# A change to a kernel

A Trainium2 kernel in raw Bass. Each change is traced through the code before it is run; then its result is given, and at the end why.

## The inputs

From the reference program:

~~~python
kernel_name = 'mk_perceiver_d1_seqx_r4_e4efa0'
~~~

The reference program's inputs, by name, type and shape:

~~~text
x: float32 [8, 64, 256]
ctx_1024: float32 [8, 1024, 256]
L0_xattn_Wq: float32 [256, 1024]
L0_xattn_Wkv: float32 [256, 2048]
L0_xattn_Wo: float32 [1024, 256]
L0_xattn_ln1_w: float32 [256]
L0_xattn_ln1_b: float32 [256]
L0_xattn_ln2_w: float32 [256]
L0_xattn_ln2_b: float32 [256]
L0_attn_norm_w: float32 [256]
L0_attn_norm_b: float32 [256]
L0_attn_W_in: float32 [256, 1024]
L0_attn_conv_w: float32 [512, 4]
L0_attn_conv_b: float32 [512]
L0_attn_x_proj_w: float32 [512, 33]
L0_attn_dt_w: float32 [512]
L0_attn_dt_b: float32 [512]
L0_attn_A_log: float32 [512, 16]
L0_attn_D: float32 [512]
L0_attn_W_out: float32 [512, 256]
L0_ffn_combine_weights: float32 [2048, 8]
L0_ffn_top_idx: int32 [512, 8]
L0_ffn_W1: float32 [8, 256, 1024]
L0_ffn_b1: float32 [8, 1024]
L0_ffn_W2: float32 [8, 1024, 256]
L0_ffn_b2: float32 [8, 256]
~~~

## The kernel

This version passes the check below. Parts that the changes do not touch are left out, as marked.

~~~python
from contextlib import ExitStack
import concourse.bass as bass
from concourse import mybir
F32 = mybir.dt.float32
F32R = mybir.dt.float32r
BF16 = mybir.dt.bfloat16
I32 = mybir.dt.int32
ALU = mybir.AluOpType
ACT = mybir.ActivationFunctionType
X = mybir.AxisListType.X
ds = bass.ds
P = 128
EPS = 1e-5
def perceiver_kernel(nc, x, ctx_in, Wq, Wkv, Wo, ln1_w, ln1_b, ln2_w, ln2_b,
                     norm_w, norm_b, W_in, conv_w, conv_b, x_proj_w, dt_w, dt_b, A_log, D_skip, W_out,
                     combine_w, top_idx, W1, b1, W2, b2, out):
    B, L, C = x.shape
    S = ctx_in.shape[1]
    INNER = Wq.shape[1]
    DH = 64
    HP = INNER // (2 * DH)
    CK = C // P
    SJ = S // P
    T = B * L
    TT = T // P
    BP = P // L
    DI = conv_w.shape[0]
    DT = DI // P
    TAPS = conv_w.shape[1]
    NS = A_log.shape[1]
    NX = x_proj_w.shape[1]
    E, _, FF = W1.shape
    FT = FF // P
    SC = top_idx.shape[0] // P
    RING = 4
    EG = E // RING
    ROUNDS = T // P
    SCALE = float(DH) ** -0.5
    GT = 4
    MISC = 8
    assert HP == MISC and C == 2 * P and P == 2 * L and SJ == 8 and TT * P == T == 512
    top = ExitStack()
    with top:
        def sem(name):
            return top.enter_context(nc.semaphore(name))
        def sb(stack, name, shape, dt=F32):
            return stack.enter_context(nc.sbuf_tensor(name, shape, dt))
        def row(v):
            return v.rearrange("(a d) -> a d", a=1)
# ... lines 50 to 52 left out
        psum = top.enter_context(nc.psum_tensor("psum", [P, 8, 512], F32))
# ... lines 54 to 107 left out
        def part(*shape):
            size = 1
            for n in shape:
                size *= n
            view = room[:, used[0]:used[0] + size]
            used[0] += size
            return view.rearrange("p (a b) -> p a b", b=shape[-1])
# ... lines 115 to 119 left out
        nwb = part(2, CK)
        a_neg = part(DT, NS)
        idx_rows = part(3, SC * E)
        exp_warm = sb(mam, "exp_warm", [P, 2])
# ... lines 124 to 137 left out
        before = sb(mam, "before", [P, P], BF16)
# ... lines 139 to 148 left out
        mres = sb(mam, "mres", [P, TT, C])
        conv = sb(mam, "conv", [P, DT, T])
        ident_r = sb(mam, "ident_r", [NX, NX], F32R)
        dbc_hi = sb(mam, "dbc_hi", [NX, T], F32R)
# ... lines 153 to 186 left out
        dtx = sb(oper, "dtx", [P, DT, T])
        xc = sb(oper, "xc", [P, DT, T])
        zs = sb(oper, "zs", [P, DT, T])
        oper.close()
# ... lines 191 to 204 left out
        TWO, LG = psum[:, 0:2, :], psum[:, 0:3, :].rearrange("p a n -> p (a n)")[:, 0:S + L]
        TP, PV, OC, MB = [psum[:, 3, :], psum[:, 4, :]], psum[:, 5, 0:C], psum[:, 6, :], psum[:, 7, :]
# ... lines 207 to 222 left out
        s_wo, s_woe = sem("s_wo"), sem("s_woe")
        (m_stat, m_ln, m_xt, m_xte, m_pad, m_xz, m_xze, m_tap, m_conv, m_xc, m_dbc, m_dhi, m_dlo, m_dt0, m_dtu, m_dta,
         m_dts, m_dtx, m_sel, m_aneg, m_b, m_bs, m_c, m_dec, m_z0, m_drv0, m_drv, m_scan, m_rd, m_acc, m_y, m_yo,
         m_x1m, m_out) = (sem("m_" + n) for n in (
             "stat ln xt xte pad xz xze tap conv xc dbc dhi dlo dt0 dtu dta dts dtx sel aneg b bs c dec z0 drv0 drv "
             "scan rd acc y yo x1m out").split())
        r_idx, r_tab, r_oh, r_cnt, r_val, r_pre, r_pos, r_b1, r_b1e = (sem("r_" + n) for n in (
            "idx tab oh cnt val pre pos b1 b1e").split())
        (f_bn, f_stat, f_ln, f_hi_done, f_lo_done, f_hl, f_ct, f_cte, f_pick, f_turn, f_turned, f_cs, f_cse, f_gat, f_gate,
         f_h, f_he, f_o, f_os, f_oh, f_ol, f_sc, f_sce, f_b2, f_b2e, f_shift, f_all, f_fin, f_done) = (sem("f_" + n) for n in (
             "bn stat ln hi lo hl ct cte pick turn turned cs cse gat gate h he o os oh ol sc sce b2 b2e shift all fin done").split())
        def count(b, hp):
            return HP * b + hp + 1
        def back(b, slot, hp, n):
            if hp >= n:
                return b, slot, hp - n
            if isinstance(b, int) and b == 0:
                return None
            return b - 1, 1 - slot, hp - n + HP
        def apart(eng):
            eng.sem_inc(s_apart, 1)
        def misc_count(b, m):
            return MISC * b + m + 1
        def misc_dst(slot, m, hi):
            if m < 4:
                k, a = m // 2, m % 2
                return (qk_hi if hi else qk_lo)[slot][:, k, a * HP // 2:(a + 1) * HP // 2]\
                    .rearrange("p h a l -> p (h a l)")
            h, k = m % 4 // 2, m % 2
            return (kvt_hi if hi else kvt_lo)[slot][:, k, h * 512:(h + 1) * 512]
        first_groups = list(zip(list(range(4, MISC)) + list(range(4)), (7, 2, 0, 1, 3, 4, 5, 6)))
        def half(slot):
            return slice(slot * L, (slot + 1) * L)
        def all_steps(loops, body, drain):
            body(0, 0, True, None)
            with loops.Fori(0, B // 2 - 1) as p:
                body(2 * p + 1, 1, True, None)
                body(2 * p + 2, 0, True, p)
            body(B - 1, 1, False, None)
            drain(B, 0, B // 2 - 1)
        def further_rounds(eng, do_round):
            eng.wait_ge(r_pos, 2)
            longest = eng.value_load(most_i[0:1, 0:1], min_val=0, max_val=T)
            with eng.If(longest > P):
                with eng.Fori(1, ROUNDS) as r:
                    do_round(r)
        block = top.enter_context(nc.Block())
        @block.sync
        def _(sp):
# ... lines 272 to 303 left out
            def load_expert(e, i):
                sp.dma_start(w1[i][:], W1[ds(e, 1)].rearrange("a (k p) n -> p (a k) n", p=P)).then_inc(ld_e[i], 16)
                sp.dma_start(w2[i][:], W2[ds(e, 1)].rearrange("a (k p) n -> p (a k) n", p=P)).then_inc(ld_e[i], 16)
# ... lines 307 to 310 left out
            sp.dma_start(b2_sb[:], b2).then_inc(ld_b2, 16)
            sp.wait_ge(m_conv, DT)
            sp.wait_ge(m_xz, 2 * DT)
            load_expert(0, 0)
            sp.wait_ge(m_scan, NS)
            load_expert(1, 1)
            load_expert(2, 2)
            sp.wait_ge(m_rd, NS)
            load_expert(3, 3)
            for e in range(RING, E):
                sp.wait_ge(f_o, e - RING + 1)
                load_expert(e, e % RING)
            def more_loads(r):
                for e in range(E):
                    sp.wait_ge(f_o, E * r + e - RING + 1)
                    load_expert(e, e % RING)
# ... lines 327 to 332 left out
        def _(pool):
            done = [0]
            def link(ins):
                done[0] += 1
                ins.then_inc(s_pool, 1)
                pool.wait_ge(s_pool, done[0])
# ... lines 339 to 348 left out
            def queries(b):
                pool.wait_ge(s_misc, MISC * (b - 1) + 4)
                apart(pool)
                pool.wait_ge(s_lcur, 3 * b)
                apart(pool)
                for h in range(2):
                    rows = slice(h * DH, (h + 1) * DH)
                    pool.tensor_copy(q_cur[rows, :, h, :], q_t[rows, :, ds(b * L, L)]).then_inc(s_qcur, 1)
                    pool.wait_ge(s_qcur, 2 * b + h + 1)
            def latents(b, slot):
                rows = half(slot)
                flat = x_lat[:].rearrange("p t c -> p (t c)")
                pool.wait_ge(s_klo, b + 1)
                apart(pool)
                pool.tensor_copy(lat_cur[rows], flat[rows, ds((b - slot) * (C // BP), C)]).then_inc(s_lcur, 1)
                pool.wait_ge(s_lcur, 3 * b + 1)
                apart(pool)
                pool.tensor_scalar(cur_hi[rows], lat_cur[rows], 1.0, 0.0, ALU.mult, ALU.add).then_inc(s_lcur, 1)
                pool.wait_ge(s_lcur, 3 * b + 2)
                pool.tensor_tensor(cur_lo[rows], lat_cur[rows], cur_hi[rows].bitcast(F32), ALU.subtract)\
                    .then_inc(s_lcur, 1)
# ... lines 370 to 401 left out
            def body(b, slot, more, pair):
                if more:
                    queries(b + 1)
                    context(b + 1, 1 - slot)
                    latents(b + 1, 1 - slot)
                    pool.wait_ge(s_lcur, 3 * (b + 2))
# ... lines 408 to 425 left out
            pool.tensor_tensor(coef_hl[:, :, :, 1], coef[:], coef_hl[:, :, :, 0].bitcast(F32), ALU.subtract)\
                .then_inc(f_hl, 1)
            for n in range(NS):
                i = n % 2
                if n > 0:
# ... lines 431 to 446 left out
        def _(dve):
            done = [0]
            def link(ins):
                done[0] += 1
                ins.then_inc(s_dve, 1)
                dve.wait_ge(s_dve, done[0])
            def stats(src, st, mv, j_n):
                for j in range(j_n):
                    last = dve.bn_stats(st[:, j, :], src[:, j, :])
                link(last)
                for j in range(j_n):
                    last = dve.bn_aggr(mv[:, j, :], st[:, j, :])
                return last
            def ctx_stats(b, part):
                if part == 0:
                    dve.wait_ge(ld_ctx, 16 * (b + 1))
                for j in range(part * SJ // 2, (part + 1) * SJ // 2):
                    last = dve.bn_stats(cstat[:, j, :], ctx_nat[:, j, :])
                if part == 1:
                    last.then_inc(s_cst, 1)
                    dve.wait_ge(s_cst, b + 1)
                    apart(dve)
                    for j in range(SJ):
                        last = dve.bn_aggr(cmv[:, j, :], cstat[:, j, :])
                    last.then_inc(s_cmv, 1)
            def misc_lo(b, slot, m, turn=None, where=MB):
                dve.wait_ge(s_mhi, misc_count(b, m if turn is None else turn))
                dve.tensor_tensor(misc_dst(slot, m, False), where,
                                  misc_dst(slot, m, True).bitcast(F32), ALU.subtract).then_inc(s_mlo, 1)
            def ctx_scale(b):
                dve.wait_ge(s_csh, b + 1)
                for j in range(SJ):
                    last = dve.tensor_scalar(ctx_nat[:, j, :], ctx_nat[:, j, :], crstd[:, j:j + 1],
                                             cshift[:, j:j + 1], ALU.mult, ALU.add)
                last.then_inc(s_cz, 1)
# ... lines 482 to 501 left out
            def tail_lo(part, now):
                b, slot, hp = now
                u = hp % 2
                high, low, where, t0, t1 = {"A": (s_hA, s_lA, TP[0], 0, 4), "B": (s_hB, s_lB, TP[1], 4, 8),
                                            "C": (s_hC, s_lC, TP[0], 8, 9)}[part]
                dve.wait_ge(high, count(b, hp))
                rows = slice(0, P) if part != "C" else half(slot)
                dve.tensor_tensor(pt_lo[u][rows, t0:t1, :],
                                  where[rows, 0:(t1 - t0) * P].rearrange("p (t m) -> p t m", m=P),
                                  pt_hi[u][rows, t0:t1, :].bitcast(F32), ALU.subtract).then_inc(low, 1)
# ... lines 512 to 541 left out
            def body(b, slot, more, pair):
                for hp in range(HP):
                    step(b, slot, hp, True, more, pair)
            def drain(b, slot, pair):
                step(b, slot, 0, False, False, pair)
                for hp in (1, 2, 3):
                    p3 = back(b, slot, hp, 3)
                    if p3[0] is not b:
                        dve.wait_ge(s_yt, count(p3[0], p3[2]))
                        dve.tensor_copy(y_t[:], OC[:, 0:C].rearrange("p (k m) -> p k m", k=CK)).then_inc(s_yte, 1)
                    if hp == 3:
                        dve.wait_ge(s_wo, pair + 1)
                        dve.tensor_tensor(x1[:, ds(pair, 1), :], x1[:, ds(pair, 1), :], MB[:, 0:C].unsqueeze(1),
                                          ALU.add).then_inc(s_woe, 1)
# ... lines 556 to 582 left out
            for d in range(DT):
                dve.wait_ge(m_tap, d + 1)
                o = conv[:, d, :].rearrange("p (b l) -> p b l", l=L)
                for k in range(1, TAPS):
                    ins = dve.scalar_tensor_tensor(out=o, in0=xpad[:, d, :, k:k + L], scalar=convw[:, d, k:k + 1],
                                                   in1=o, op0=ALU.mult, op1=ALU.add)
                    if k < TAPS - 1:
                        link(ins)
                ins.then_inc(m_conv, 1)
            dve.wait_ge(m_dhi, 1)
            dve.tensor_tensor(dbc_lo[:], psum[0:NX, 2, :], dbc_hi[:].bitcast(F32), ALU.subtract).then_inc(m_dlo, 1)
# ... lines 594 to 599 left out
            for d in range(DT):
                last = dve.tensor_scalar(state[0][:, d, :], psum[:, 3, :], dvec[:, 1, d:d + 1], dvec[:, 2, d:d + 1],
                                         ALU.mult, ALU.add)
            last.then_inc(m_dtu, 1)
            dve.wait_ge(r_pre, 1)
            link(dve.tensor_tensor(slot_of[:], psum[:, 7, 64:64 + TT * E].rearrange("p (t e) -> p t e", e=E),
                                   valid[:], ALU.mult))
            dve.tensor_scalar(slot_of[:], slot_of[:], 1.0, None, ALU.subtract).then_inc(r_pos, 1)
            link(dve.tensor_reduce(most[:], psum[:, 7, 128:128 + E], X, ALU.max))
            dve.tensor_copy(most_i[:], most[:]).then_inc(r_pos, 1)
            def picks(r):
                if not isinstance(r, int):
                    dve.wait_ge(f_cs, r)
                    dve.wait_ge(f_gat, EG * CK * r)
                    apart(dve)
                    dve.tensor_scalar(slot_of[:], slot_of[:], -float(P), None, ALU.add).then_inc(f_shift, 1)
                    dve.wait_ge(f_shift, r)
                    apart(dve)
                dve.tensor_tensor(pick[:].rearrange("p t e s -> p (t e) s"),
                                  iota_f[:].unsqueeze(1).to_broadcast((P, TT * E, P)),
                                  slot_of[:].rearrange("p t e -> p (t e)").unsqueeze(2).to_broadcast((P, TT * E, P)),
                                  ALU.is_equal).then_inc(f_pick, 1)
            dve.wait_ge(r_pos, 2)
            picks(0)
            dve.wait_ge(m_dta, DT)
            dve.wait_ge(m_dtu, 1)
            dve.scalar_tensor_tensor(out=dts[:], in0=state[0][:], scalar=0.0, in1=read[1][:],
                                     op0=ALU.max, op1=ALU.add).then_inc(m_dts, 1)
            dve.wait_ge(m_dts, 1)
            dve.tensor_tensor(dtx[:], dts[:], xc[:], ALU.mult).then_inc(m_dtx, 1)
            dve.wait_ge(m_dtx, 1)
            dve.wait_ge(m_bs, 1)
            dve.tensor_tensor(drive[0][:], dtx[:], bmat[0][:].unsqueeze(1).to_broadcast((P, DT, T)), ALU.mult)\
                .then_inc(m_drv0, 1)
            for n in range(NS):
                i = n % 2
                dve.wait_ge(m_z0, n + 1)
                if n == 0:
                    dve.wait_ge(m_drv0, 1)
                else:
                    dve.wait_ge(m_drv, n)
                flat = "p a b -> p (a b)"
                dve.tensor_tensor_scan(state[i][:].rearrange(flat), dec[i][:].rearrange(flat),
                                       drive[i][:].rearrange(flat), 0.0, ALU.mult, ALU.add).then_inc(m_scan, 1)
                dve.wait_ge(m_scan, n + 1)
                dve.wait_ge(m_c, n + 1)
                if n >= 2:
                    dve.wait_ge(m_acc, n - 1)
                dve.tensor_tensor(read[i][:], state[i][:], psum[:, 5 + i:6 + i, :].to_broadcast((P, DT, T)),
                                  ALU.mult).then_inc(m_rd, 1)
            for d in range(DT):
                dve.wait_ge(m_acc, NS + d)
                link(dve.scalar_tensor_tensor(out=conv[:, d, :], in0=xc[:, d, :], scalar=dvec[:, 3, d:d + 1],
                                              in1=psum[:, d, :], op0=ALU.mult, op1=ALU.add))
                dve.tensor_tensor(conv[:, d, :], conv[:, d, :], zs[:, d, :], ALU.mult).then_inc(m_y, 1)
            dve.wait_ge(m_x1m, 1)
            for t in range(TT):
                dve.wait_ge(m_yo, t + 1)
                dve.tensor_tensor(x1[:, t, :], x1[:, t, :], psum[:, 4 + t, 0:C], ALU.add).then_inc(m_out, 1)
            for t in range(TT):
                dve.wait_ge(m_out, t + 1)
                dve.bn_stats(fstat[:, t, :], x1[:, t, :]).then_inc(f_bn, 1)
            for t in range(TT):
                dve.wait_ge(f_bn, t + 1)
                last = dve.bn_aggr(fmv[:, t, :], fstat[:, t, :])
            last.then_inc(f_stat, 1)
            dve.wait_ge(f_rs, 1)
            for t in range(TT):
                last = dve.tensor_scalar(f_nat[:, t, :], x1[:, t, :], fmv[:, t, 0:1], frstd[:, t:t + 1],
                                         ALU.subtract, ALU.mult)
                last.then_inc(f_ln, 1)
            for t in range(TT):
                dve.wait_ge(f_hi_done, t + 1)
                dve.tensor_tensor(f_lo[:, t, :], f_nat[:, t, :], f_hi[:, t, :].bitcast(F32), ALU.subtract)\
                    .then_inc(f_lo_done, 1)
            def expert_round(r):
                dve.wait_ge(f_cs, r + 1)
                apart(dve)
                dve.tensor_reduce(coef_slot[:], psum[:, 4, 0:2 * E].rearrange("p (e h) -> p e h", h=2), X, ALU.add)\
                    .then_inc(f_cse, 1)
                dve.wait_ge(f_cse, r + 1)
                apart(dve)
                with dve.Fori(0, EG) as q:
                    for i in range(RING):
                        e = E * r + RING * q + i
                        dve.wait_ge(f_o, e + 1)
                        dve.tensor_scalar(o_s[:], psum[:, 4 + i % 2, 0:C], coef_slot[:, ds(RING * q + i, 1)], None,
                                          ALU.mult).then_inc(f_os, 1)
                        dve.wait_ge(f_oh, e + 1)
                        dve.tensor_tensor(o_lo[:], o_s[:], o_hi[:].bitcast(F32), ALU.subtract).then_inc(f_ol, 1)
                    dve.wait_ge(f_sc, EG * r + q + 1)
                    for k in range(CK):
                        dve.tensor_tensor(acc_t[:, k, :], acc_t[:, k, :], psum[:, 6 + k, :], ALU.add)\
                            .then_inc(f_sce, 1)
                    dve.wait_ge(f_sce, CK * (EG * r + q + 2))
            dve.wait_ge(f_b2e, CK)
            dve.sem_inc(f_sce, CK)
            expert_round(0)
            def next_round(r):
                picks(r)
                expert_round(r)
            further_rounds(dve, next_round)
            dve.sem_inc(f_all, ROUNDS)
            for t in range(TT):
                dve.wait_ge(f_fin, t + 1)
                dve.tensor_tensor(res_nat[:, t, :], x1[:, t, :], psum[:, t, 0:C], ALU.add).then_inc(f_done, 1)
        @block.scalar
        def _(act):
            for g in range(HP // 2):
                act.wait_ge(s_pwk, g + 1)
                act.activation(wk_t[:, 2 * g:2 * g + 2, :], TP[g % 2].rearrange("p (a c) -> p a c", c=C), ACT.Copy)\
                    .then_inc(s_pwke, 1)
            act.wait_ge(s_pevac, 1)
            act.activation(latt_hi[:], TWO, ACT.Copy).then_inc(s_pevac, 1)
            for t in range(HP):
                act.wait_ge(s_pq, t + 1)
                act.activation(q_t[:, t, :], psum[:, 5 + t % 2, :], ACT.Copy).then_inc(s_pqe, 1)
            act.wait_ge(s_pqe, HP)
            act.wait_ge(s_id, 1)
            for h in range(2):
                rows = slice(h * DH, (h + 1) * DH)
                act.activation(q_cur[rows, :, h, :], q_t[rows, :, 0:L], ACT.Copy).then_inc(s_qcur, 1)
            def misc_hi(b, slot, m, turn=None, where=MB):
                act.wait_ge(s_misc, misc_count(b, m if turn is None else turn))
                act.activation(misc_dst(slot, m, True), where, ACT.Copy).then_inc(s_mhi, 1)
            for n, (m, bank) in enumerate(first_groups):
                misc_hi(0, 0, m, n, psum[:, bank, :])
            def tail_hi(part, now):
                b, slot, hp = now
                u = hp % 2
                turned, high, where, t0, t1 = {"A": (s_tA, s_hA, TP[0], 0, 4), "B": (s_tB, s_hB, TP[1], 4, 8),
                                               "C": (s_tC, s_hC, TP[0], 8, 9)}[part]
                act.wait_ge(turned, count(b, hp))
                rows = slice(0, P) if part != "C" else half(slot)
                act.activation(pt_hi[u][rows, t0:t1, :],
                               where[rows, 0:(t1 - t0) * P].rearrange("p (t m) -> p t m", m=P), ACT.Copy)\
                    .then_inc(high, 1)
            def mean_value(now):
                b, slot, hp = now
                act.wait_ge(s_pv, count(b, hp))
                act.wait_ge(s_rd, count(b, hp))
                before = back(b, slot, hp, 1)
                if before:
                    act.wait_ge(s_yt, count(before[0], before[2]))
                act.activation(y_n[:], PV, ACT.Copy, scale=rden[slot][:, hp:hp + 1]).then_inc(s_y, 1)
            def keep_out(now, pair):
                b, slot, hp = now
                act.wait_ge(s_o, count(b, hp))
                if slot == 0 and pair is not None:
                    act.wait_ge(s_wo, pair + 1)
                act.activation(o_t[:, hp, slot * L:(slot + 1) * L], OC[:, C:C + L], ACT.Copy).then_inc(s_oe, 1)
            def step(b, slot, hp, live, more, pair):
                p1, p2, p3 = (back(b, slot, hp, n) for n in (1, 2, 3))
                if p3:
                    mean_value(p3)
                if p1:
                    if p3:
                        act.wait_ge(s_pv, count(p3[0], p3[2]))
                    tail_hi("A", p1)
                    tail_hi("B", p1)
                if live:
                    act.wait_ge(s_nb, count(b, hp))
                    if p2:
                        act.wait_ge(s_tC, count(p2[0], p2[2]))
                    act.activation(prob[hp % 2][:], LG, ACT.Exp, bias=nbias[slot][:, hp:hp + 1], scale=SCALE,
                                   accum_out=den[slot][:, hp:hp + 1]).then_inc(s_exp, 1)
                if p1:
                    tail_hi("C", p1)
                if p3:
                    keep_out(p3, pair if hp >= 3 else None)
                if more:
                    misc_hi(b + 1, 1 - slot, hp)
            def body(b, slot, more, pair):
                for hp in range(HP):
                    step(b, slot, hp, True, more, pair)
            def drain(b, slot, pair):
                step(b, slot, 0, False, False, None)
                for hp in (1, 2):
                    p3 = back(b, slot, hp, 3)
                    mean_value(p3)
                    keep_out(p3, None)
            all_steps(act, body, drain)
            act.wait_ge(ld_mam, 16 * 11)
            act.activation(a_neg[:], a_neg[:], ACT.Exp).then_inc(m_aneg, 1)
            act.wait_ge(m_aneg, 1)
            act.activation(a_neg[:], a_neg[:], ACT.Copy, scale=-1.0).then_inc(m_aneg, 1)
            act.wait_ge(m_xt, 2)
            act.activation(xn_t[:, 1, :], psum[:, 1, :], ACT.Identity, scale=nwb[:, 0, 1:2], bias=nwb[:, 1, 1:2])\
                .then_inc(m_xte, 1)
            act.wait_ge(m_pad, 1)
            for d in range(DT):
                act.wait_ge(m_xz, d + 1)
                act.activation(xpad[:, d, :, TAPS - 1:], psum[:, d % 2, :].rearrange("p (b l) -> p b l", l=L),
                               ACT.Copy).then_inc(m_xze, 1)
                act.wait_ge(m_xze, d + 1)
                act.activation(conv[:, d, :].rearrange("p (b l) -> p b l", l=L), xpad[:, d, :, 0:L], ACT.Identity,
                               scale=convw[:, d, 0:1], bias=dvec[:, 0, d:d + 1]).then_inc(m_tap, 1)
            def gate(t):
                act.wait_ge(m_xz, DT + t + 1)
                act.activation(zs[:, t, :], psum[:, t % 2, :], ACT.Silu).then_inc(m_xze, 1)
            for t in range(DT):
                gate(t)
            act.wait_ge(r_b1, 1)
            act.activation(b1_t[:], psum[:, 6, 0:E * FT], ACT.Copy).then_inc(r_b1e, 1)
            for d in range(DT):
                act.wait_ge(m_conv, d + 1)
                act.activation(xc[:, d, :], conv[:, d, :], ACT.Silu).then_inc(m_xc, 1)
            act.wait_ge(m_dbc, 1)
            act.activation(dbc_hi[:], psum[0:NX, 2, :], ACT.Copy).then_inc(m_dhi, 1)
            act.activation(exp_warm[:, 0:1], a_neg[:, 0, 0:1], ACT.Exp)
            act.wait_ge(m_dt0, 2)
            for d in range(DT):
                act.activation(read[0][:, d, :], psum[:, 2, :], ACT.Abs, scale=dvec[:, 1, d:d + 1],
                               bias=dvec[:, 2, d:d + 1]).then_inc(s_act, 1)
            for d in range(DT):
                act.wait_ge(s_act, d + 1)
                act.activation(read[0][:, d, :], read[0][:, d, :], ACT.Exp, scale=-1.0).then_inc(s_act, 1)
            for d in range(DT):
                act.wait_ge(s_act, DT + d + 1)
                act.activation(read[1][:, d, :], read[0][:, d, :], ACT.Ln, bias=1.0).then_inc(m_dta, 1)
            def b_row(n):
                act.wait_ge(m_b, n + 1)
                if n == 2:
                    act.wait_ge(m_drv0, 1)
                elif n > 2:
                    act.wait_ge(m_drv, n - 2)
                act.activation(bmat[n % 2][:], psum[:, 4, :], ACT.Copy).then_inc(m_bs, 1)
            act.activation(exp_warm[:, 1:2], a_neg[:, 0, 0:1], ACT.Exp)
            for n in range(2):
                b_row(n)
            act.wait_ge(m_dts, 1)
            for n in range(NS):
                i = n % 2
                if n >= 2:
                    b_row(n)
                    act.wait_ge(m_scan, n - 1)
                for d in range(DT):
                    last = act.activation(dec[i][:, d, :], dts[:, d, :], ACT.Exp, scale=a_neg[:, d, n:n + 1])
                last.then_inc(m_dec, 1)
                job = n - 4
                if 0 <= job < E:
                    act.wait_ge(f_turn, job + 1)
                    act.activation(pick_t[:, job, :], psum[:, 7, :], ACT.Copy).then_inc(f_turned, 1)
                elif job == E:
                    act.wait_ge(f_ct, 1)
                    act.activation(coef_t[:], psum[0:E, 7, :], ACT.Copy).then_inc(f_cte, 1)
                elif job == E + 1:
                    act.wait_ge(f_b2, 1)
                    act.activation(acc_t[:, 0, :], psum[:, 7, :], ACT.Copy).then_inc(f_b2e, 1)
                elif job == E + 2:
                    act.wait_ge(f_b2, 2)
                    act.activation(acc_t[:, 1, :], psum[:, 7, :], ACT.Copy).then_inc(f_b2e, 1)
            def turned(r, half):
                for e in range(half * RING, (half + 1) * RING):
                    act.wait_ge(f_turn, E * r + e + 1)
                    act.activation(pick_t[:, e, :], psum[:, 4 + e % RING, :], ACT.Copy).then_inc(f_turned, 1)
            def expert_round(r):
                for g in range(EG):
                    for k in range(CK):
                        act.wait_ge(f_gat, CK * EG * r + CK * g + k + 1)
                        act.activation(xg_t[:, k, g * RING:(g + 1) * RING, :],
                                       psum[:, CK * g + k, :].rearrange("p (e s) -> p e s", s=P), ACT.Copy)\
                            .then_inc(f_gate, 1)
                with act.Fori(0, EG) as q:
                    for i in range(RING):
                        e = E * r + RING * q + i
                        for f in range(FT):
                            act.wait_ge(f_h, FT * e + f + 1)
                            act.activation(hid[:, f, :], psum[:, f % 4, 0:P], ACT.Gelu_apprx_tanh,
                                           bias=b1_t[:, ds(FT * (RING * q + i) + f, 1)]).then_inc(f_he, 1)
                        act.wait_ge(f_os, e + 1)
                        act.activation(o_hi[:], o_s[:], ACT.Copy).then_inc(f_oh, 1)
            for t in range(TT):
                act.wait_ge(f_ln, t + 1)
                act.activation(f_hi[:, t, :], f_nat[:, t, :], ACT.Copy).then_inc(f_hi_done, 1)
            expert_round(0)
            def next_round(r):
                turned(r, 0)
                turned(r, 1)
                expert_round(r)
            further_rounds(act, next_round)
        @block.tensor
        def _(pe):
            pe.wait_ge(s_id, 1)
            pe.wait_ge(ld_wk, 16)
            for g in range(HP // 2):
                if g >= 2:
                    pe.wait_ge(s_pwke, g - 1)
                for a in range(2):
                    for k in range(CK):
                        last = pe.transpose(TP[g % 2][:, (2 * a + k) * P:(2 * a + k + 1) * P],
                                            wk_nat[:, k, (2 * g + a) * P:(2 * g + a + 1) * P], ident[:])
                last.then_inc(s_pwk, 1)
            pe.wait_ge(s_pln, 1)
            for k in range(CK):
                for t in range(TT):
                    last = pe.transpose(psum[:, k, t * P:(t + 1) * P], x_lat[:, t, k * P:(k + 1) * P], ident[:])
            last.then_inc(s_platt, 1)
            pe.wait_ge(s_pevac, 1)
            pe.wait_ge(ld_wq, 16)
            for t in range(HP):
                if t >= 2:
                    pe.wait_ge(s_pqe, t - 1)
                for k in range(CK):
                    last = pe.matmul(psum[:, 5 + t % 2, :], wq_sb[:, k, t * P:(t + 1) * P], latt[:, k, :],
                                     start=(k == 0), stop=(k == CK - 1))
                last.then_inc(s_pq, 1)
            def misc(b, slot, m, after=None, where=MB):
                if after is not None:
                    pe.wait_ge(s_woe, after)
                if not (isinstance(b, int) and b == 0):
                    pe.wait_ge(s_mlo, misc_count(b, m) - 1)
                if m < 4:
                    k, a = m // 2, m % 2
                    if m == 0:
                        pe.wait_ge(s_qcur, 2 * b + 2)
                    for n in range(HP // 2):
                        hp = a * HP // 2 + n
                        last = pe.matmul(where[:, n * P:(n + 1) * P], wk_t[:, hp, k * P:(k + 1) * P],
                                         q_cur[:, hp].rearrange("p a l -> p (a l)"), start=True, stop=True)
                else:
                    h, k = m % 4 // 2, m % 2
                    if k == 0:
                        pe.wait_ge(s_cn, 2 * b + h + 1)
                    for j in range(4):
                        last = pe.transpose(where[:, j * P:(j + 1) * P], ctx_nat[:, 4 * h + j, k * P:(k + 1) * P],
                                            ident[:])
                last.then_inc(s_misc, 1)
            pe.wait_ge(s_pwke, HP // 2)
            for n, (m, bank) in enumerate(first_groups):
                if n == 2:
                    pe.wait_ge(s_plo, 1)
                if bank == 5:
                    pe.wait_ge(s_pqe, HP)
                misc(0, 0, m, where=psum[:, bank, :])
            def logits(b, slot, hp):
                for k in range(CK):
                    for q, x_, own in ((qk_hi, kvt_hi, latt_hi), (qk_hi, kvt_lo, latt_lo), (qk_lo, kvt_hi, latt_hi)):
                        w = q[slot][:, k, hp].rearrange("p a l -> p (a l)")
                        first, final = k == 0 and q is qk_hi and x_ is kvt_hi, k == CK - 1 and q is qk_lo
                        for n in range(2):
                            pe.matmul(psum[:, n, :], w, x_[slot][:, k, n * 512:(n + 1) * 512],
                                      start=first, stop=final)
                        last = pe.matmul(psum[:, 2, 0:L], w, own[:, k, ds(b * L, L)], start=first, stop=final)
                last.then_inc(s_lg, 1)
            def turn(now, part):
                b, slot, hp = now
                if part == "C":
                    pe.wait_ge(s_lA, count(b, hp))
                    apart(pe)
                    if slot == 0:
                        last = pe.transpose(TP[0][0:L, 0:P], prob[hp % 2][:, S:S + L], ident[:])
                    else:
                        last = pe.matmul(TP[0][half(slot), 0:P], prob[hp % 2][:, S:S + L], ident[:],
                                         start=True, stop=True)
                    last.then_inc(s_tC, 1)
                    return
                before = back(b, slot, hp, 1)
                if before:
                    pe.wait_ge(s_lC, count(before[0], before[2]))
                for n, done in ((0, s_tA), (1, s_tB)):
                    for j in range(4):
                        last = pe.transpose(TP[n][:, j * P:(j + 1) * P],
                                            prob[hp % 2][:, (4 * n + j) * P:(4 * n + j + 1) * P], ident[:])
                    last.then_inc(done, 1)
            def times_rows(now):
                b, slot, hp = now
                pe.wait_ge(s_lC, count(b, hp))
                if hp == 0:
                    pe.wait_ge(s_klo, b + 1)
                    pe.wait_ge(s_lcur, 3 * b + 3)
                before = back(b, slot, hp, 1)
                if before:
                    pe.wait_ge(s_y, count(before[0], before[2]))
                u = hp % 2
                for j in range(SJ):
                    for w, x_ in ((pt_hi, kvn_hi), (pt_hi, kvn_lo), (pt_lo, kvn_hi)):
                        pe.matmul(PV, w[u][:, j, :], x_[slot][:, j, :],
                                  start=(j == 0 and w is pt_hi and x_ is kvn_hi), stop=False)
                rows = half(slot)
                for n, (w, x_) in enumerate(((pt_hi, cur_hi), (pt_hi, cur_lo), (pt_lo, cur_hi))):
                    last = pe.matmul(PV, w[u][rows, SJ, :], x_[rows], start=False, stop=(n == 2))
                last.then_inc(s_pv, 1)
            def turn_value(now):
                b, slot, hp = now
                pe.wait_ge(s_y, count(b, hp))
                before = back(b, slot, hp, 1)
                if before:
                    pe.wait_ge(s_oe, count(before[0], before[2]))
                for k in range(CK):
                    last = pe.transpose(OC[:, k * P:(k + 1) * P], y_n[:, k * P:(k + 1) * P], ident[:])
                last.then_inc(s_yt, 1)
            def head_out(now):
                b, slot, hp = now
                pe.wait_ge(s_yte, count(b, hp))
                for h in range(2):
                    for k in range(CK):
                        last = pe.matmul(OC[h * DH:(h + 1) * DH, C:C + L],
                                         wv[:, k, (2 * hp + h) * DH:(2 * hp + h + 1) * DH],
                                         y_t[:, k, h * L:(h + 1) * L], start=(k == 0), stop=(k == CK - 1))
                last.then_inc(s_o, 1)
            def out_proj(pair, seen, first=0, final=HP):
                pe.wait_ge(s_oe, HP * (2 * pair + 1) + final)
                pe.wait_ge(s_mlo, seen)
                for hp in range(first, final):
                    last = pe.matmul(MB[:, 0:C], o_t[:, hp, :], wo[:, hp, :], start=(hp == 0), stop=(hp == HP - 1))
                if final == HP:
                    last.then_inc(s_wo, 1)
            def step(b, slot, hp, live, more, pair):
                p1, p2, p3 = (back(b, slot, hp, n) for n in (1, 2, 3))
                if live:
                    if hp == 0:
                        pe.wait_ge(s_mlo, MISC * (b + 1))
                    if p1:
                        pe.wait_ge(s_exp, count(p1[0], p1[2]))
                    logits(b, slot, hp)
                if p1:
                    if not live:
                        pe.wait_ge(s_exp, count(p1[0], p1[2]))
                    turn(p1, "AB")
                if p3:
                    turn_value(p3)
                if slot == 0 and hp == 3 and pair is not None:
                    out_proj(pair, misc_count(b + 1, hp) - 1)
                if p2:
                    times_rows(p2)
                if p1:
                    turn(p1, "C")
                if p3:
                    head_out(p3)
                if more:
                    misc(b + 1, 1 - slot, hp, pair + 1 if slot == 0 and hp == 3 and pair is not None else None)
            def body(b, slot, more, pair):
                for hp in range(HP):
                    step(b, slot, hp, True, more, pair)
            def drain(b, slot, pair):
                step(b, slot, 0, False, False, None)
                turn_value(back(b, slot, 1, 3))
                times_rows(back(b, slot, 1, 2))
                head_out(back(b, slot, 1, 3))
                out_proj(pair, MISC * B, 0, HP - 2)
                turn_value(back(b, slot, 2, 3))
                head_out(back(b, slot, 2, 3))
                out_proj(pair, MISC * B, HP - 2, HP)
            pe.wait_ge(ld_wvo, 48)
            all_steps(pe, body, drain)
            for t in range(TT):
                pe.wait_ge(m_ln, t + 1)
                for k in range(CK):
                    last = pe.transpose(psum[:, k, t * P:(t + 1) * P], xn[:, t, k * P:(k + 1) * P], ident[:])
                    if t == TT - 1:
                        last.then_inc(m_xt, 1)
            pe.wait_ge(m_xte, 2)
            def in_proj(t):
                if t >= 2:
                    pe.wait_ge(m_xze, t - 1)
                for k in range(CK):
                    last = pe.matmul(psum[:, t % 2, :], win[:, k, t * P:(t + 1) * P], xn_t[:, k, :],
                                     start=(k == 0), stop=(k == CK - 1))
                last.then_inc(m_xz, 1)
# ... lines 1060 to 1063 left out
            for d in range(DT):
                pe.wait_ge(m_xc, d + 1)
                last = pe.matmul(psum[0:NX, 2, :], wxp[:, d, :], xc[:, d, :], start=(d == 0), stop=(d == DT - 1))
            last.then_inc(m_dbc, 1)
            def spread(where, r):
                same = ident_r[:, r:r + 1].to_broadcast((NX, P))
                pe.matmul(where, same, dbc_hi[:], start=True, stop=False)
                return pe.matmul(where, same, dbc_lo[:], start=False, stop=True)
# ... lines 1072 to 1091 left out
            def spread_in(n):
                if n >= 1:
                    pe.wait_ge(m_bs, n)
                spread(psum[:, 4, :], 1 + n).then_inc(m_b, 1)
            def spread_out(n):
                if n >= 2:
                    pe.wait_ge(m_rd, n - 1)
                spread(psum[:, 5 + n % 2, :], 1 + NS + n).then_inc(m_c, 1)
            def turn_pick(e, bank):
                for t in range(TT):
                    last = pe.transpose(psum[:, bank, t * P:(t + 1) * P], pick[:, t, e, :].bitcast(F32), ident[:])
                last.then_inc(f_turn, 1)
# ... lines 1104 to 1108 left out
            spread_in(2)
            for n in range(NS):
                if n + 3 < NS:
                    spread_in(n + 3)
                if n == 0:
                    pe.wait_ge(m_xze, 2 * DT)
                pe.wait_ge(m_rd, n + 1)
                for d in range(DT):
                    last = pe.matmul(psum[:, d, :], ident[:], read[n % 2][:, d, :], start=(n == 0),
                                     stop=(n == NS - 1))
                    if n == NS - 1:
                        last.then_inc(m_acc, 1)
                if n < NS - 1:
                    last.then_inc(m_acc, 1)
                if n + 2 < NS:
                    spread_out(n + 2)
                job = n - 2
                if 0 <= job < E:
                    if job == 0:
                        pe.wait_ge(f_pick, 1)
                        pe.wait_ge(r_pos, 2)
                    else:
                        pe.wait_ge(f_turned, job)
                    turn_pick(job, 7)
                elif job == E:
                    pe.wait_ge(f_turned, E)
                    for t in range(TT):
                        last = pe.transpose(psum[0:E, 7, t * P:(t + 1) * P], coef[:, t, :], ident[:])
                    last.then_inc(f_ct, 1)
                elif job == E + 1:
                    pe.wait_ge(f_cte, 1)
                    pe.wait_ge(ld_b2, 16)
                    pe.matmul(psum[:, 7, :], b2_sb[:, 0:P], coef_t[:], start=True, stop=True).then_inc(f_b2, 1)
                elif job == E + 2:
                    pe.wait_ge(f_b2e, 1)
                    pe.matmul(psum[:, 7, :], b2_sb[:, P:2 * P], coef_t[:], start=True, stop=True).then_inc(f_b2, 1)
            def turn_picks(r, half):
                for e in range(half * RING, (half + 1) * RING):
                    if half == 1:
                        pe.wait_ge(f_turned, E * r + e - RING + 1)
                    turn_pick(e, 4 + e % RING)
            pe.wait_ge(m_bs, NS)
            pe.wait_ge(m_rd, NS)
            pe.wait_ge(f_b2e, CK)
            for d in range(DT):
                pe.wait_ge(m_y, d + 1)
                for t in range(TT):
                    last = pe.matmul(psum[:, 4 + t, 0:C], conv[:, d, t * P:(t + 1) * P], wout[:, d, :],
                                     start=(d == 0), stop=(d == DT - 1))
                    if d == DT - 1:
                        last.then_inc(m_yo, 1)
            def slot_weights(r):
                pe.wait_ge(f_hl, 1)
                if not isinstance(r, int):
                    pe.wait_ge(f_turned, E * r + RING + 1)
                for e in range(E):
                    for t in range(TT):
                        last = pe.matmul(psum[:, 4, 2 * e:2 * e + 2], pick[:, t, e, :], coef_hl[:, t, e, :],
                                         start=(t == 0), stop=(t == TT - 1))
                last.then_inc(f_cs, 1)
# ... lines 1169 to 1178 left out
                def to_tokens(q, i):
                    pe.wait_ge(f_ol, E * r + RING * q + i + 1)
                    if i == 0:
                        pe.wait_ge(f_sce, CK * (EG * r + q + 1))
                    for k in range(CK):
                        for part in (o_hi, o_lo):
                            last = pe.matmul(psum[:, 6 + k, :], part[:, k * P:(k + 1) * P],
                                             pick_t[:, ds(RING * q + i, 1), :].rearrange("p e t -> p (e t)"),
                                             start=(i == 0 and part is o_hi), stop=(i == RING - 1 and part is o_lo))
                    return last
# ... lines 1189 to 1215 left out
            def next_round(r):
                pe.wait_ge(f_pick, r + 1)
                pe.wait_ge(f_sce, CK * (EG * r + 1))
                turn_picks(r, 0)
                turn_picks(r, 1)
                slot_weights(r)
                expert_round(r)
# ... lines 1223 to 1228 left out
_INS = ['x', 'ctx_1024', 'L0_xattn_Wq', 'L0_xattn_Wkv', 'L0_xattn_Wo', 'L0_xattn_ln1_w', 'L0_xattn_ln1_b',
# ... lines 1230 to 1233 left out
_OUTS = [((8, 64, 256), 'float32')]
def kernel(**inputs):
# ... lines 1236 to 1241 left out
    for name in _INS:
        a = _np.ascontiguousarray(inputs[name])
        arrays[f"in_{name}_dram"] = a
        args.append(nc.dram_tensor(f"in_{name}_dram", a.shape, _mybir.dt.from_np(a.dtype), kind="ExternalInput").ap())
    for i, (shape, dtype) in enumerate(_OUTS):
        dt = _mybir.dt.from_np(_np.dtype(dtype))
        args.append(nc.dram_tensor(f"out_{i}_dram", shape, dt, kind="ExternalOutput").ap())
# ... lines 1249 to 1253 left out
~~~

## The check

Each version is built for the chip and then run in the instruction-level simulator with its race detector on. The run must end, and the outputs must be finite and agree with the reference within bounds. A version can fail by a data race, a semaphore race, a deadlock, NaN or inf, wrong values, a read of memory that it has not written, or a refusal by the build. The simulator fills memory that was never written with NaN and refuses most reads of bytes that still belong to an earlier tile. The race detector takes semaphore waits and drains, with what follows from them, as order. Queue order serves between TensorE's matmuls and transposes, except in the row-tile case below; on another engine it does not order a compute instruction's write after an earlier compute instruction's read, whatever the distance. It also counts as data races, when nothing orders them, two engines on one PSUM bank and 32-partition quadrant, reads included; two matmuls from different row tiles of one tiling mode into one bank and quadrant; and two Pool instructions in which different Q7 cores both read or both write the same 16 partitions, the cores being counted from each operand's start partition. A wait on an engine's compute instruction covers its earlier compute instructions. Most reads of SBUF or PSUM bytes last written under another tensor's name are refused, padding included.

## Change 1, to the kernel above

~~~diff
--- before.py
+++ after.py
@@ -797,13 +797,12 @@
             def gate(t):
                 act.wait_ge(m_xz, DT + t + 1)
                 act.activation(zs[:, t, :], psum[:, t % 2, :], ACT.Silu).then_inc(m_xze, 1)
-            for t in range(DT):
-                gate(t)
+            for d in range(DT):
+                gate(d)
+                act.wait_ge(m_conv, d + 1)
+                act.activation(xc[:, d, :], conv[:, d, :], ACT.Silu).then_inc(m_xc, 1)
             act.wait_ge(r_b1, 1)
             act.activation(b1_t[:], psum[:, 6, 0:E * FT], ACT.Copy).then_inc(r_b1e, 1)
-            for d in range(DT):
-                act.wait_ge(m_conv, d + 1)
-                act.activation(xc[:, d, :], conv[:, d, :], ACT.Silu).then_inc(m_xc, 1)
             act.wait_ge(m_dbc, 1)
             act.activation(dbc_hi[:], psum[0:NX, 2, :], ACT.Copy).then_inc(m_dhi, 1)
             act.activation(exp_warm[:, 0:1], a_neg[:, 0, 0:1], ACT.Exp)
@@ -831,12 +830,13 @@
             for n in range(NS):
                 i = n % 2
                 if n >= 2:
-                    b_row(n)
                     act.wait_ge(m_scan, n - 1)
                 for d in range(DT):
                     last = act.activation(dec[i][:, d, :], dts[:, d, :], ACT.Exp, scale=a_neg[:, d, n:n + 1])
                 last.then_inc(m_dec, 1)
-                job = n - 4
+                if n + 2 < NS:
+                    b_row(n + 2)
+                job = n - 5
                 if 0 <= job < E:
                     act.wait_ge(f_turn, job + 1)
                     act.activation(pick_t[:, job, :], psum[:, 7, :], ACT.Copy).then_inc(f_turned, 1)
~~~

### Trace

1. Hunks in order.
 - Hunk 1 (scalar): the `gate(t)` loop and the `xc` loop become one loop. Per d it runs `gate(d)` (banks 0/1, `zs`, m_xz, m_xze), then a wait on m_conv and Silu of `conv` into `xc` (m_xc). The r_b1 evacuation of bank 6 now follows both.
 - Hunk 2 (scalar): `b_row(n)` leaves the top of iteration n. `b_row(n + 2)` comes after dec(n), touching m_b, m_drv, bank 4, `bmat`, m_bs. `job = n - 4` becomes `job = n - 5`, touching f_turn/f_turned, bank 7, `pick_t`, `coef_t`, `acc_t`.

2. Hunk 1: can the m_conv wait hang? `m_conv` comes from VectorE after `dve.wait_ge(m_tap, d + 1)`. All DT m_tap increments precede this loop on ScalarE, and the printed convolution code needs nothing from a gate. `in_proj` tile DT+d waits `m_xze` at DT+d-1, which for d=0,1 is met by the xpad copies and for d=2 by gate(0). gate(0) is issued before the wait for m_conv 1, so the tensor queue is fed. `xc` still reads `conv[:, d, :]` after its m_conv, and counts of m_xze and m_xc stay one per d. Placement of `xc` relative to other storage is partly left out; the printed lines show no new conflict.

3. Hunk 2, coverage: b_row(0) and b_row(1) run before the loop, n=0 gives b_row(2), n=1 gives b_row(3), and n=NS-3 gives b_row(NS-1). Each row is copied once, in order. How big is NS? `turned(r, 0)` and `turned(r, 1)` cover 2*RING = 8 experts, so E=8. The old code needed job E+2=10 at n=14 for `f_b2e` to reach CK=2, so NS is at least 15. The guard `n + 2 < NS` is therefore true at n=5.

4. Is `bmat[n % 2]` overwritten too soon? b_row(2) waits `m_drv0` 1, the VectorE reader of bmat[0]. b_row(n+2) for n>0 waits `m_drv` n. On the numbering that VectorE uses (`dve.wait_ge(m_drv, n)` before scan n), that is drive n finished reading bmat[n%2]. The Pool loop that increments m_drv is partly left out, but the wait inside `b_row` is unchanged, so moving the call does not drop it.

5. dec[i] is still guarded by `act.wait_ge(m_scan, n - 1)` for n>=2: at n=2 it waits scan 0, and at n=5 scan 3. That wait stays ahead of the Exp writes.

6. Tensor side of m_b: `spread_in(2)` precedes the loop, giving m_b=3. Iteration n starts with `spread_in(n + 3)`, so iteration 3 brings m_b to 7 and iteration 4 to 8. spread_in(n+3) waits m_bs n+3, supplied by b_row(n+2) in ScalarE iteration n. At iteration 3 that is m_bs 6 from b_row(5), in ScalarE iteration 3. That in turn needs m_b 6 from spread_in(5), tensor iteration 2. This pair alone closes.

7. Now the jobs. Tensor `job = n - 2`: iteration 2 does turn_pick(0, 7), and f_turn becomes 1. Iteration 3 has job 1 and executes `pe.wait_ge(f_turned, job)` with job=1. Who gives f_turned 1? ScalarE job 0, now at n=5 rather than n=4.

8. Can ScalarE reach job 0 at n=5 while tensor iteration 3 is held? ScalarE n=4: m_scan 3, dec(4), b_row(6) waits `m_b` 7, given by spread_in(6) at the start of tensor iteration 3, met. Its m_drv 4 also needs only scans and rows already supplied: drive 4 uses row 4. Job is -1, skipped.
 ScalarE n=5: it waits m_scan 4, that is scans 0 to 3. VectorE read 3 needs m_acc 2, from tensor iterations 0 and 1, so nothing holds it there. dec(5) is issued. Then `b_row(n + 2)` is b_row(7), whose first line waits `m_b` at 8. The eighth increment is spread_in(7), first line of tensor iteration 4.

9. Cycle: tensor iteration 3 waits f_turned 1; ScalarE issues job 0 only after b_row(7); b_row(7) waits m_b 8; tensor iteration 4 is behind the iteration-3 wait. Could f_turned be raised elsewhere? The other increments are in `turned`, which runs after this loop on the same engine. Could m_b be higher through the unprinted lines 1104 to 1108? They precede the loop, and row numbering in `spread_in(2)` leaves rows 0 and 1 for them. The passing b_row counts agree with one increment per row. Nothing breaks the circle.

10. Is it the shift or the move that matters? With job 0 at n=4, the preceding b_row(6) needs m_b 7, already supplied by tensor iteration 3. The one-step later job crosses that margin. VectorE and Pool then stop too, since no further dec or m_acc arrives; sync remains on m_scan NS.

11. Weighing: hunk 1 shows no fault in the printed lines, and the bmat and dec guards hold. The cycle is independent of timing and is met in the first third of the scan loop. The forecast is a hang between the scalar and tensor queues, with m_b at 7 and f_turned at 0.

Verdict before the run: it deadlocks (chance of passing: 3 in 100).

### Result

The version deadlocked.

~~~text
DeadlockException: Deadlock detected!
simulate(): machine quiescent with 41 timeline(s) still parked — deadlock:
  core 0 I-102: parked on SemWait { wait: SyncWait { sync_type: semaphore, id: 199, ant_name: Some("m_scan"), wait_mode: sem_ge_imm, wait_value: Some(16), wait_reg: None }, receive_overhead_ns: 0 }
  core 0 I-1461: parked on SemWait { wait: SyncWait { sync_type: semaphore, id: 196, ant_name: Some("m_z0"), wait_mode: sem_ge_imm, wait_value: Some(7), wait_reg: None }, receive_overhead_ns: 11 }
  core 0 I-2573: parked on SemWait { wait: SyncWait { sync_type: semaphore, id: 192, ant_name: Some("m_b"), wait_mode: sem_ge_imm, wait_value: Some(8), wait_reg: None }, receive_overhead_ns: 4 }
  core 0 I-504: parked on SemWait { wait: SyncWait { sync_type: semaphore, id: 195, ant_name: Some("m_dec"), wait_mode: sem_ge_imm, wait_value: Some(7), wait_reg: None }, receive_overhead_ns: 35 }
  core 0 I-6159: parked on SemWait { wait: SyncWait { sync_type: semaphore, id: 225, ant_name: Some("f_turned"), wait_mode: sem_ge_imm, wait_value: Some(1), wait_reg: None }, receive_overhead_ns: 29 }
[cut]
~~~

## Trying a fix

Step 9 found this cycle: the message's `m_b` 8 is ScalarE inside `b_row(7)`, and `f_turned` 1 is TensorE before `turn_pick(1, 7)`. One repair is to raise `f_turned` before awaiting that `m_b`; running the job before `b_row(n + 2)` keeps both the early row and `n - 5`.

~~~diff
--- before.py
+++ after.py
@@ -835,6 +835,4 @@
                     last = act.activation(dec[i][:, d, :], dts[:, d, :], ACT.Exp, scale=a_neg[:, d, n:n + 1])
                 last.then_inc(m_dec, 1)
-                if n + 2 < NS:
-                    b_row(n + 2)
                 job = n - 5
                 if 0 <= job < E:
@@ -850,4 +848,6 @@
                     act.wait_ge(f_b2, 2)
                     act.activation(acc_t[:, 1, :], psum[:, 7, :], ACT.Copy).then_inc(f_b2e, 1)
+                if n + 2 < NS:
+                    b_row(n + 2)
             def turned(r, half):
                 for e in range(half * RING, (half + 1) * RING):
~~~

ScalarE iteration n now runs job n-5, fed by TensorE iteration n-3, before awaiting `m_b` n+3 from TensorE iteration n-1. The wait of iteration n-2 for `f_turned` n-4 is thus met. With NS 16, job E+2 still runs at n=15, and every guard of `bmat` and `dec` stays. The remaining risk is a storage race from hunk 1's earlier `xc` writes, which left-out placement could hide; a pass is likely. Chance of passing: 88 in 100.

The patched version passed the check.

The pass confirms that with job n-5 ahead of `b_row(n + 2)` the loops finish with right values and no reported race; the patched version was not run on a chip. The patch cures the fault. No line of the change is undone, but each later row copy now queues behind that iteration's job. Restoring `job = n - 4` is another place to mend by the code; it gives up the shift. Hunk 1 was not tested alone.

## Why change 1 failed

The deciding rule comes from the code: an increment behind a wait on its own queue cannot feed that wait. Before the change, job 0 ran at n=4 after b_row(4), which needs only `m_b` 5, so the copy never stood behind a row that TensorE could not yet supply.

A chip would hang too (not run); the Trainium skill's page "Debugging Trainium Hangs" names unsatisfiable semaphore waits as a cause.

The trace in hindsight. Steps 6 to 9 decided it and hold. Step 3 put NS at no less than 15; the parked `m_scan` wait at 16, set against `sp.wait_ge(m_scan, NS)`, shows that NS is 16, so job E + 2 = 10 at n=15 still runs. Steps 2 and 4 leaned partly on left-out placement and Pool lines. The patched version keeps hunk 1, the early `b_row` rows and `job = n - 5`, and its pass shows that together, in the new order, they satisfy the check.

To carry over. When a software-pipelined loop prefetches further ahead or delays a side job, write for each iteration the semaphore value each wait needs and the peer iteration that supplies it. Then check that no increment the peer needs to get there sits behind that wait on the same queue.
